# A change to a kernel

A Trainium2 kernel in raw Bass. Each change is traced through the code before it is run; then its result is given, and at the end why.

## The inputs

From the reference program:

~~~python
kernel_name = 'mk_flamingo_gated_d1_seqx_r4_ce8df3'
~~~

The reference program's inputs, by name, type and shape:

~~~text
x: float32 [4, 512, 512]
ctx_1024: float32 [4, 512, 256]
g_xattn: float32 [1]
g_ffn: float32 [1]
L0_xattn_in_proj_w: float32 [512, 256]
L0_xattn_conv_w: float32 [512, 4]
L0_xattn_conv_b: float32 [512]
L0_xattn_x_proj_w: float32 [48, 512]
L0_xattn_dt_proj_w: float32 [512, 16]
L0_xattn_dt_proj_b: float32 [512]
L0_xattn_A_log: float32 [512, 16]
L0_xattn_D: float32 [512]
L0_ffn_gate_w: float32 [16, 512]
L0_ffn_w13: float32 [16, 704, 512]
L0_ffn_w2: float32 [16, 512, 352]
L0_ffn_sw13: float32 [1408, 512]
L0_ffn_sw2: float32 [512, 704]
~~~

## The kernel

This version passes the check below. Parts that the changes do not touch are left out, as marked.

~~~python
from contextlib import ExitStack
import concourse.bass as bass
from concourse import mybir
F32 = mybir.dt.float32
F32R = mybir.dt.float32r
I32 = mybir.dt.int32
U32 = mybir.dt.uint32
ALU = mybir.AluOpType
ACT = mybir.ActivationFunctionType
AX = mybir.AxisListType
P = 128
NB, L, H = 4, 512, 512
DM, DI, DS, DR, DC = 256, 512, 16, 16, 4
J = DI // P
TC = L // P
KC = DM // P
E, TOPK, I = 16, 6, 352
NX = E + 2
HK = H // P
IP = 384
IK = IP // P
WCOLS = HK * 2 * I + IK * H
W2AT = HK * 2 * I
ROW = H + NX + 2
TOKENS = NB * L
TT = TOKENS // P
NS = 2 * TT
ROUTED = TOPK * TT + E
TILES = NS + ROUTED
NT = TILES + 8
NR = E * TT + 16
TC1 = (NB - 1) * TC
SHARE = WCOLS // 2
PEELED = NS - 1
AHEAD = 5
EARLY = 4
DTP, BP, CP, XP = 0, 32, 64, 80
# ... lines 38 to 65 stand in the diff
    late = 2 if kind in ("xlt", "gate") else 1 if kind == "szt" else 0
    return at % 2, (q + late) * USES[at % 2] + at // 2
def batch_steps(work, b):
    first, last = isinstance(b, int) and b < 1, isinstance(b, int) and b >= NB - 1
    scanned = not isinstance(b, int) or 0 <= b < NB
    out = []
    for n in range(DS):
# ... lines 73 to 79 stand in the diff
            elif scanned or (whose == "both" and not (isinstance(b, int) and b < 0)):
                out.append((kind, b, i))
            else:
                out.append(("skip", b, (kind, i)))
    return out
def stage_a(eng, work, handlers, between=None):
    def run(b):
        for kind, q, i in batch_steps(work, b):
            if kind in handlers:
                handlers[kind](q, i)
    run(-1)
    if between:
        between()
    for b in range(NB):
        run(b)
def mamba_moe(nc, x, ctxT, g_x, g_f, inT, convw, convb, xpT, dtwT, dtb, alog, dvec,
              gateT, wall, ident_d, iota_d, tri_d, ones_d, reset_d, steps_d, tile_d, ids_d, trash_d, out):
    rows_d = nc.dram_tensor("token_rows", (TOKENS + P, ROW), F32, kind="Internal").ap()
    acc_d = nc.dram_tensor("sums", (TOKENS + P, H), F32, kind="Internal").ap()
    list_d = nc.dram_tensor("token_lists", (P * NR, 1), I32, kind="Internal").ap()
# ... lines 100 to 102 left out
    rows_v = rows_d[0:TOKENS, :].rearrange("(b c p) h -> b p c h", p=P, c=TC)
    with ExitStack() as ctx:
        def alloc(stack, name, shape, dt=F32):
            return stack.enter_context(nc.sbuf_tensor(name, shape, dt))
        def sem(name):
            return ctx.enter_context(nc.semaphore(name))
        banks = [ctx.enter_context(nc.psum_tensor(f"bank{i}", [P, 512], F32)) for i in range(8)]
        ysum, dbu, misc = banks[0:4], banks[4:6], banks[6:8]
        ident = alloc(ctx, "ident", [P, P])
        sel = alloc(ctx, "sel", [P, E, TT])
        ids = alloc(ctx, "ids", [P, NS], I32)
# ... lines 114 to 116 left out
        reset = alloc(ctx, "reset", [P, E, TT])
        steps = alloc(ctx, "steps", [P, TT])
        tileno = alloc(ctx, "tileno", [P, 2, NT])
        iotab = alloc(ctx, "iotab", [P, E])
        xt = alloc(ctx, "xt", [P, 4, ROW])
        choice = alloc(ctx, "choice", [P, TT, TOPK])
        mem = ExitStack()
        delta0 = alloc(mem, "delta0", [P, J, L])
        duT0 = alloc(mem, "duT0", [P, TC, DI])
# ... lines 126 to 132 stand in the diff
        xd = alloc(mem, "xd", [XP, L])
        dtw = alloc(mem, "dtw", [DR, DI])
        dskm = alloc(mem, "dskm", [P, J, P])
        gt = alloc(mem, "gt", [P, 2, TC, DI])
        dA = alloc(mem, "dA", [P, 8, L])
        crow = alloc(mem, "crow", [P, 4, L])
        delta1 = alloc(mem, "delta1", [P, J, L])
        duT1 = alloc(mem, "duT1", [P, TC, DI])
        u1 = alloc(mem, "u1", [P, J, L])
        hs = alloc(mem, "hs", [P, 4, L])
        hc = alloc(mem, "hc", [P, 4, L])
        xlT = alloc(mem, "xlT", [P, TC, HK, P])
        szT = alloc(mem, "szT", [P, TC, H])
        delta, duT, u = (delta0, delta1), (duT0, duT1), (u0, u1)
# ... lines 147 to 160 left out
        zero = alloc(mem, "zero", [P, ROW])
        xrow = alloc(mem, "xrow", [P, 2, TC, H])
        sz = xt[:, :, 0:L]
# ... lines 164 to 169 left out
        nmr2 = alloc(mem, "nmr2", [P, TC])
        du = alloc(mem, "du", [P, J, L])
        y = du
        btn = alloc(mem, "btn", [P, TC, DS])
        btc = alloc(mem, "btc", [P, TC, DS])
# ... lines 175 to 181 stand in the diff
        sm = alloc(mem, "sm", [P, TC])
        rsm = alloc(mem, "rsm", [P, TC])
# ... lines 184 to 192 stand in the diff
        mem.close()
        wraw = alloc(ctx, "wraw", [P, WCOLS])
        w = alloc(ctx, "w", [P, 4 * WCOLS], F32R)
        sg = alloc(ctx, "sg", [P, 2, I])
        am = alloc(ctx, "am", [P, 2, IP])
        ys = alloc(ctx, "ys", [P, 4, H])
        cc = alloc(ctx, "cc", [P, 2])
        slot = alloc(ctx, "slot", [P, NT])
        xh = alloc(ctx, "xh", [P, 2, H], F32R)
        xl = alloc(ctx, "xl", [P, 2, H], F32R)
        ah = alloc(ctx, "ah", [P, 2, IP], F32R)
        al = alloc(ctx, "al", [P, 2, IP], F32R)
        upto = alloc(ctx, "upto", [P, E, TC1])
        rank = alloc(ctx, "rank", [P, E, TC1])
        ranki = alloc(ctx, "ranki", [P, E, TC1], I32)
        lowi = alloc(ctx, "lowi", [P, E, TC1], I32)
        highi = alloc(ctx, "highi", [P, E, TC1], I32)
        place = alloc(ctx, "place", [P, E, TC1])
# ... lines 211 to 235 left out
        full = [sem("misc_full0"), sem("misc_full1")]
# ... lines 237 to 250 left out
        raised = sem("raised")
# ... lines 252 to 254 left out
        st_done = sem("st_done")
        delta_done = sem("delta_done")
# ... lines 257 to 266 left out
        dskm_done = sem("dskm_done")
        x2_done = sem("x2_done")
        xadd_done = sem("xadd_done")
        bag2_done = sem("bag2_done")
        rstd2_done = sem("rstd2_done")
# ... lines 272 to 277 stand in the diff
        wh_done = sem("wh_done")
        wl_done = sem("wl_done")
        loaded = [sem(f"loaded{i}") for i in range(4)]
        gathered = [sem(f"gathered{i}") for i in range(4)]
# ... lines 282 to 288 stand in the diff
        counts_read = sem("counts_read")
        pos_ready = sem("pos_ready")
        epi_full = sem("epi_full")
        epi_gone = sem("epi_gone")
        listed = sem("listed")
# ... lines 294 to 311 left out
        GATE_STEPS = 15
        N_CONST = 13
        N_PLAN = 7
        def at_least(eng, s, v):
            if isinstance(v, int) and v <= 0:
                return
            eng.wait_ge(s, v)
        waited = {e: sem(f"waited_{e}") for e in ("sp", "act", "dve", "pe", "pool")}
        def apart(eng, s, v, who):
            at_least(eng, s, v)
            if not isinstance(v, int):
                eng.sem_inc(waited[who], 1)
        def through(t, s):
            return 16 * (t // 4 + 1) if isinstance(t, int) else 4 * t + 16 - 4 * s
        def rows_in(eng, t, s, m, who):
            if isinstance(t, int) and t < NS:
                eng.wait_ge(loaded[s], 16 * (t // 4 + 1))
# ... lines 329 to 338 left out
        def _(sp):
# ... lines 340 to 345 left out
            with nc.allow_non_contiguous_dma(reason="per-channel vectors of 512 values"):
                for dst, src in consts:
                    sp.dma_start(dst[:], src).then_inc(const_in, 16)
                sp.wait_ge(zero_done, 1)
                sp.dma_start(rows_d[TOKENS:TOKENS + P, :], zero[:]).then_inc(rows_stored, 16)
                sp.dma_start(acc_d[TOKENS:TOKENS + P, :], zero[:, 0:H]).then_inc(base_stored, 16)
                sp.dma_start(list_d.rearrange("(p t) a -> p (t a)", p=P), trash_d).then_inc(blank_in, 16)
            def load(q, _):
# ... lines 354 to 356 left out
                sp.dma_start(ctxt[:], ctxT[bass.ds(q, 1)].rearrange("a (k p) t -> p (a k) t", p=P)).then_inc(ctx_in, 16)
            def xrow_(q, _):
# ... lines 359 to 361 left out
                sp.dma_start(xrow[:, bass.ds(q % 2, 1)].rearrange("p a c h -> p (a c) h"),
                             x_rows[bass.ds(q, 1)].rearrange("a p c h -> p (a c) h")).then_inc(xrow_in, 16)
            def xproj(q, _):
                bank, m = use("xproj", 0, q)
                apart(sp, gone[bank], m + 1, "sp")
                sp.dma_start(c_d[bass.ds(q, 1)].rearrange("a n t -> (a n) t"), xd[CP:CP + DS, :]).then_inc(cd_stored, 16)
            def c_row(b, n):
                if n == 0:
                    apart(sp, cd_stored, 16 * (b + 1), "sp")
                apart(sp, hc_done, (b * DS + n - 3) * J, "sp")
                src = c_d[bass.ds(b, 1), n, :].rearrange("a t -> (a t)")
                sp.dma_start(crow[:, n % 4, :], src.partition_broadcast(P)).then_inc(crow_in[n % 4], 16)
            def step(b, n):
                if n + 3 < DS:
                    c_row(b, n + 3)
                elif b < NB - 1:
                    c_row(b + 1, n + 3 - DS)
                if b == NB - 1 and n == 2:
                    sp.wait_ge(dA_done, b * DS * J)
                    sp.wait_ge(g_done, b * DS)
                    sp.wait_ge(summed, (b - 1) * DS * J + J)
                    fetch(0)
                if b == NB - 1 and n == DS - 1:
                    bank, m = use("szt", 3, b)
                    sp.wait_ge(full[bank], m + 1)
                    for t in range(4):
                        x_load(t)
                    fetch(1)
# ... lines 390 to 399 stand in the diff
                for dst, src in ((ids[:], ids_d), (tri[:], tri_d), (ones[:], ones_d),
                                 (reset[:], reset_d), (steps[:], steps_d), (tileno[:], tile_d), (iotab[:], iota_d)):
                    sp.dma_start(dst, src).then_inc(plan_in, 16)
            def fetch(e):
# ... lines 404 to 422 stand in the diff
            with sp.Fori(3, NX) as e:
                fetch(e)
            sp.wait_ge(meta_ready, 2)
            tiles = tiles_but_12(sp) + 12
            for s in range(4):
                apart(sp, added[s], 4 * tiles, "sp")
            sp.dma_start(out.rearrange("b s h -> (b s) h"), acc_d[0:TOKENS, :]).then_inc(copied, 16)
            sp.wait_ge(copied, 16)
        @block.scalar
        def _(act):
# ... lines 433 to 437 left out
            def evacuate(stage, i, q, dst, cols, parts=P):
                bank, m = use(stage, i, q)
                apart(act, full[bank], m + 1, "act")
                nc.scalar.copy(dst, misc[bank][0:parts, 0:cols]).then_inc(gone[bank], 1)
            def rstd_(b, _):
                own = not (isinstance(b, int) and b == NB)
# ... lines 444 to 456 left out
            def inproj(q, j):
                bank, m = use("inproj", j, q)
                act.wait_ge(full[bank], m + 1)
                if j == 0:
                    at_least(act, summed, (q - 2) * DS * J + J)
                nc.scalar.activation(u[q % 2][:, j, :], misc[bank][:], ACT.Copy, scale=cw[:, j, 3:4]).then_inc(tap_done, 1)
# ... lines 463 to 468 left out
            def siluz(b, _):
                apart(act, nmr_done, b + 1, "act")
                if b > 0:
                    bank, m = use("szt", 3, b - 1)
                    act.wait_ge(full[bank], m + 1)
# ... lines 474 to 476 left out
            def xproj(q, _):
                at_least(act, cd_stored, 16 * q)
                if not (isinstance(q, int) and q == 0):
                    bank, m = use("bt", 0, q - 1)
                    act.wait_ge(full[bank], m + 1)
                evacuate("xproj", 0, q, xd[:], L, XP)
            def bt(q, _):
                evacuate("bt", 0, q, btn[:].rearrange("p c n -> p (c n)"), TC * DS)
            def decay(q, j):
# ... lines 486 to 489 left out
                nc.scalar.activation(du[:, j, :], misc[bank][:], ACT.Abs, bias=dtbias[:, j:j + 1]).then_inc(gone[bank], 1)
                act.wait_ge(gone[bank], m + 1)
                nc.scalar.activation(du[:, j, :], du[:, j, :], ACT.Exp, scale=-1.0).then_inc(se_done, 1)
            def softplus(q, _):
                at_least(act, delta_done, J * q)
                for j in range(J):
                    act.wait_ge(se_done, J * q + j + 1)
                    nc.scalar.activation(sw[:, j, :], du[:, j, :], ACT.Ln, bias=one[:]).then_inc(sw_done, 1)
            def norm(b, _):
                act.wait_ge(nmr2_done, b + 1)
                act.wait_ge(rows_stored, 16 * (b + 1))
                for t in range(TC):
                    nc.scalar.activation(rowb[:, t, 0:H], xrow[:, b % 2, t, :], ACT.Identity, bias=nmr2[:, t:t + 1],
                                         scale=rstd2[:, t:t + 1]).then_inc(norm_done, 1)
            def dut(q, j):
                bank, m = use("dut", j, q)
                apart(act, full[bank], m + 1, "act")
                nc.scalar.copy(duT[q % 2][:, :, j * P:(j + 1) * P],
                               misc[bank][:].rearrange("p (c t) -> p c t", t=P)).then_inc(gone[bank], 1)
            def szt(b, t):
                bank, m = use("szt", t, b)
                act.wait_ge(full[bank], m + 1)
                at_least(act, y_done, TC * (b - 1) + t + 1)
                nc.scalar.activation(szT[:, t, :], misc[bank][:], ACT.Copy, scale=tgx[:, 0:1]).then_inc(gone[bank], 1)
                act.sem_inc(szt_done, 1)
            def step(b, n):
# ... lines 516 to 533 left out
                if b == NB - 1 and n == 7:
                    act.wait_ge(delta_done, J * NB)
                    act.wait_ge(summed, (b - 1) * DS * J + J)
                    split_high(0, 0)
            def xlt(b, t):
                evacuate("xlt", t, b, xlT[:, t, :, :].rearrange("p k m -> p (k m)"), H)
            def gate(b, _):
                bank, m = use("gate", 0, b)
                act.wait_ge(gone[bank], m + 1)
                nc.scalar.activation(ex[:], lgs[:], ACT.Exp).then_inc(exp_done, 1)
# ... lines 544 to 617 left out
        def _(pool):
            def step(b, n):
                pool.wait_ge(crow_in[n % 4], 16 * (b * (DS // 4) + n // 4 + 1))
                for j in range(J):
                    i = (b * DS + n) * J + j
                    pool.wait_ge(scanned, i + 1)
                    at_least(pool, summed, i - 3)
                    nc.gpsimd.tensor_tensor(hc[:, j, :], hs[:, j, :], crow[:, n % 4, :], ALU.mult).then_inc(hc_done, 1)
                if b == NB - 1 and n >= 8:
                    if n == 8:
                        pool.wait_ge(wh_done, 2)
                        pool.wait_ge(delta_done, J * NB)
# ... lines 630 to 632 left out
            def low_piece(e, k, pieces):
                size, base = WCOLS // pieces, (e % 2) * 2 * WCOLS
                at = k * size
                low = nc.gpsimd.tensor_tensor(w[:, base + WCOLS + at:base + WCOLS + at + size], wraw[:, at:at + size],
                                              w[:, base + at:base + at + size], ALU.subtract)
                if k == pieces - 1:
                    low.then_inc(wl_done, 1)
            def x2_(b, t):
                pool.wait_ge(y_done, TC * b + t + 1)
                nc.gpsimd.tensor_tensor(xrow[:, b % 2, t, :], y[:, t, :], xrow[:, b % 2, t, :], ALU.add).then_inc(xadd_done, 1)
# ... lines 643 to 648 stand in the diff
                apart(pool, wh_done, 2 * (e + 1), "pool")
                nc.gpsimd.tensor_tensor(columns(w, at + WCOLS, WCOLS), wraw[:], columns(w, at, WCOLS), ALU.subtract).then_inc(wl_done, 1)
            def gather(t, s):
                apart(pool, xt_turned, t - 3, "pool")
                apart(pool, cc_done, t - 3, "pool")
                apart(pool, gid_done, t + 1, "pool")
                pool.indirect_dma_start(xt[:, s, :], None, rows_d[:, :],
                                        bass.IndirectOffsetOnAxis(ap=gid[:, s:s + 1], axis=0)).then_inc(gathered[s], 16)
# ... lines 657 to 659 left out
            def add(t, s):
                apart(pool, ys_done, t + 1, "pool")
                which = ids[:, t:t + 1] if isinstance(t, int) and t < NS else aid[:, s:s + 1]
                if not (isinstance(t, int) and t < NS):
                    apart(pool, aid_done, t + 1, "pool")
                pool.indirect_dma_start(acc_d[:, :], bass.IndirectOffsetOnAxis(ap=which, axis=0), ys[:, s, :], None,
                                        compute_op=ALU.add).then_inc(added[s], 16)
            def list_tokens(i):
# ... lines 668 to 671 left out
                if i == TC1 * TOPK // 4:
                    pool.wait_ge(pos_ready, 2)
                for c in range(4 * i, 4 * i + 4):
                    chunk = c % TC1 if c < TC1 * TOPK else TC1 + (c - TC1 * TOPK) % TC
                    pool.indirect_dma_start(list_d[:, :], bass.IndirectOffsetOnAxis(ap=posi[:, c:c + 1], axis=0),
                                            ids[:, chunk:chunk + 1], None).then_inc(listed, 16)
            def next_weights(t):
                e = pool.value_load(meta[0:1, 2, bass.ds(t, 1)], min_val=0, max_val=NX - 1)
                with pool.If(e > 0):
                    split_low(e)
            def expert_starts(t, k):
                first = pool.value_load(meta[0:1, 3, bass.ds(t, 1)], min_val=0, max_val=1)
                with pool.If(first > 0):
                    all_added(t, k)
            for t in range(TC):
                x2_(NB - 1, t)
# ... lines 688 to 693 stand in the diff
                    split_low(2)
                    all_added(t, 0)
                if t == TC1:
                    pool.wait_ge(base_stored, 16 * (NB + 1))
                add(t, t % 4)
# ... lines 699 to 702 left out
                if t + 1 < TT * TOPK // 4:
                    list_tokens(t + 1)
                elif t + 1 == TT * TOPK // 4:
                    pool.wait_ge(listed, 16 * TOPK * TT)
# ... lines 707 to 709 left out
            with pool.Fori(0, groups - 2) as i:
                for k in range(4):
                    t = 4 * i + NS + k
                    gather(t + AHEAD, (k + AHEAD) % 4)
                    next_weights(t)
                    expert_starts(t, k)
                    add(t, k)
            rest = tiles_but_12(pool) + 4
            for k in range(8):
                if k + AHEAD < 8:
                    gather(rest + k + AHEAD, (k + AHEAD) % 4)
                next_weights(rest + k)
                expert_starts(rest + k, k % 4)
                add(rest + k, k % 4)
        @block.vector
        def _(dve):
            nc.vector.memset(eps[:], LN_EPS)
            nc.vector.memset(one[:], 1.0).then_inc(setup_dve, 1)
# ... lines 728 to 733 stand in the diff
            dve.wait_ge(setup_dve, 3)
            nc.vector.tensor_scalar(rowb[:, :, H:H + 2], rowb[:, :, H:H + 2], tgf[:, 0:1], None,
                                    ALU.mult).then_inc(setup_dve, 1)
            def stats(q, _):
                apart(dve, xrow_in, 16 * (q + 1), "dve")
                if not (isinstance(q, int) and q == 0):
                    apart(dve, siluz_done, J * q, "dve")
                for c in range(TC):
                    nc.vector.bn_stats(bst[:, c, :], xrow[:, bass.ds(q % 2, 1), c, :].rearrange("p a h -> p (a h)")).then_inc(bst_done, 1)
# ... lines 743 to 746 left out
            def nmr_(b, _):
                if b > 0:
                    dve.wait_ge(rstd2_done, b)
                    at_least(dve, norm_done, TC * (b - 1))
                    nc.vector.scalar_tensor_tensor(out=nmr2[:], in0=bag2[:, :, 0], scalar=-1.0, in1=rstd2[:],
                                                   op0=ALU.mult, op1=ALU.mult).then_inc(nmr2_done, 1)
                if b < NB:
                    dve.wait_ge(rstd_done, b + 1)
                    nc.vector.scalar_tensor_tensor(out=nmr[:], in0=bag[:, :, 0], scalar=-1.0, in1=rstd[:],
                                                   op0=ALU.mult, op1=ALU.mult).then_inc(nmr_done, 1)
            def inproj(q, j):
                bank, m = use("inproj", j, q)
                dve.wait_ge(tap_done, J * q + j + 1)
                uj = u[q % 2][:, j, :]
                for k in (2, 1, 0):
                    late = 3 - k
                    if late > 1:
                        dve.wait_ge(conv_done, 2 * (J * q + j) + late - 1)
                    nc.vector.scalar_tensor_tensor(out=uj[:, late:L], in0=misc[bank][:, 0:L - late], scalar=cw[:, j, k:k + 1],
                                                   in1=uj[:, late:L], op0=ALU.mult, op1=ALU.add).then_inc(conv_done if k else gone[bank], 1)
            def row(a, q, j):
                return a[:, bass.ds(q % 2, 1), j, :].rearrange("p a t -> p (a t)")
            def dt(q, j):
                bank, m = use("dt", j, q)
                if j == 0:
                    if not (isinstance(q, int) and q < 2):
                        apart(dve, dA_done, (q - 1) * DS * J, "dve")
                dve.wait_ge(full[bank], m + 1)
                nc.vector.tensor_scalar(delta[q % 2][:, j, :], misc[bank][:], dtbias[:, j:j + 1], 0.0, ALU.add, ALU.max).then_inc(floor_done, 1)
            def delta_(q, j):
# ... lines 777 to 787 stand in the diff
            def step(b, n):
                for j in range(J):
                    i = (b * DS + n) * J + j
                    dve.wait_ge(dA_done, i + 1)
                    dve.wait_ge(turned, i + 1)
                    at_least(dve, hc_done, i - 3)
                    nc.vector.tensor_tensor_scan(hs[:, j, :], dA[:, 4 * (n % 2) + j, :], dbu[j % 2][:], 0.0,
                                                 ALU.mult, ALU.add).then_inc(scanned, 1)
            def y_(b, _):
                if b == NB - 1:
                    bank, m = use("szt", 3, b)
                else:
                    bank, m = use("dut", 3, b + 1)
                dve.wait_ge(full[bank], m + 1)
                bank, m = use("szt", 3, b)
                dve.wait_ge(gone[bank], m + 1)
                dve.wait_ge(summed, (b + 1) * DS * J)
                for t in range(TC):
                    nc.vector.tensor_tensor(y[:, t, :], ysum[t][:], szT[:, t, :], ALU.mult).then_inc(y_done, 1)
            def x2_(b, t):
                dve.wait_ge(xadd_done, TC * b + t + 1)
                nc.vector.bn_stats(bst2[:, t, :], row(xrow, b, t)).then_inc(x2_done, 1)
# ... lines 810 to 814 left out
            def gate(b, part):
                last = b == NB - 1
                done = [(0, 1, 7)[part]]
                steps = GATE_STEPS * b
                def chained(ins):
                    ins.then_inc(gate_step, 1)
                    done[0] += 1
                    apart(dve, gate_step, steps + done[0], "dve")
                if part == 0:
                    bank, m = use("gate", 0, b)
                    at = banks[6] if last else misc[bank]
                    logits = at[:, 0:TC * E].rearrange("p (c e) -> p c e", e=E)
                    if last:
                        dve.wait_ge(epi_full, TC + 1)
                    else:
                        dve.wait_ge(full[bank], m + 1)
                    chained(nc.vector.tensor_reduce(mx[:], logits, AX.X, ALU.max))
                    nc.vector.tensor_tensor(lgs[:], logits, mx[:].unsqueeze(2).to_broadcast([P, TC, E]),
                                            ALU.subtract).then_inc(epi_gone if last else gone[bank], 1)
                    return
                if part == 2:
                    gate_late(b, chained)
                    assert done[0] == GATE_STEPS
                    return
                dve.wait_ge(exp_done, b + 1)
                chained(nc.vector.tensor_reduce(sm[:], ex[:], AX.X, ALU.add))
                chained(nc.vector.reciprocal(rsm[:], sm[:]))
                chained(nc.vector.tensor_tensor(sc[:], ex[:], rsm[:].unsqueeze(2).to_broadcast([P, TC, E]), ALU.mult))
                for t in range(TC):
                    ins = nc.vector.max(m8[:, t, :], sc[:, t, :])
                chained(ins)
# ... lines 846 to 866 stand in the diff
            def chained(ins):
                ins.then_inc(plan_step, 1)
                steps_done[0] += 1
                dve.wait_ge(plan_step, steps_done[0])
            def rank_tokens(part):
                chunks, at = (TC1, TC)[part], (0, TC1)[part]
                before = banks[6][:, 0:E * chunks].rearrange("p (e c) -> p e c", c=chunks)
                total = banks[6][:, E * TC1:E * (TC1 + chunks)].rearrange("p (e c) -> p e c", c=chunks)
                sums, ranks = upto[:, :, 0:chunks], rank[:, :, 0:chunks]
# ... lines 876 to 879 left out
                for e in range(E):
                    ins = nc.vector.tensor_tensor_scan(upto[:, e, 0:chunks], reset[:, e, 0:chunks], rank[:, e, 0:chunks], 0.0, ALU.mult, ALU.add)
                chained(ins)
                chained(nc.vector.tensor_tensor(ranks, sums, ranks, ALU.subtract))
                if part == 1:
                    chained(nc.vector.tensor_tensor(ranks, ranks, count_e[:].unsqueeze(2).to_broadcast([P, E, chunks]), ALU.add))
                nc.vector.tensor_tensor(ranki[:, :, 0:chunks], ranks, before, ALU.add).then_inc(counts_read, 1)
# ... lines 887 to 892 left out
            def place_tokens(part):
                chunks = (TC1, TC)[part]
# ... lines 895 to 899 left out
            def match_choices(part):
                chunks, at = (TC1, TC)[part], (0, TC1)[part]
# ... lines 902 to 905 left out
            def place_choices(part):
                chunks, at = (TC1, TC)[part], (0, TC1)[part]
                chained(nc.vector.tensor_reduce(posf[:, 0:chunks], eqb[:, 0:chunks], AX.X, ALU.add))
                nc.vector.tensor_copy(posi[:, at * TOPK:(at + chunks) * TOPK].rearrange("p (k c) -> p c k", c=chunks),
                                      posf[:, 0:chunks]).then_inc(pos_ready, 1)
# ... lines 911 to 931 left out
            def fill_table():
# ... lines 933 to 942 left out
                nc.vector.scalar_tensor_tensor(out=meta[:, 2, :], in0=slot[:], scalar=1.0, in1=fresh[:],
                                               op0=ALU.add, op1=ALU.mult).then_inc(meta_ready, 1)
            def x_low(t, s):
                dve.wait_ge(xh_done, t + 1)
                at_least(dve, up_done, t - 1)
                nc.vector.tensor_tensor(xl[:, s, :], banks[4][:], xh[:, s, :], ALU.subtract).then_inc(xl_done, 1)
            def take_weight(t, s4, m=None):
# ... lines 950 to 955 left out
                nc.vector.tensor_copy(cc[:, s4 % 2:s4 % 2 + 1], xt[:, s4, H - 1 + e:H + e] if isinstance(e, int) else xt[:, s4, bass.ds(H - 1 + e, 1)]).then_inc(cc_done, 1)
            def ids_column(t):
                return dve.value_load(meta[0:1, 4, bass.ds(t, 1)], min_val=0, max_val=NR - 1)
            def gather_ids(t, s4):
                nc.vector.tensor_copy(gid[:, s4:s4 + 1], lists[:, bass.ds(ids_column(t), 1)]).then_inc(gid_done, 1)
            def add_ids(t, s4):
                apart(dve, added[s4], through(t - 4, s4), "dve")
                nc.vector.tensor_copy(aid[:, s4:s4 + 1], lists[:, bass.ds(ids_column(t), 1)]).then_inc(aid_done, 1)
            def multiply(t, s):
# ... lines 965 to 967 left out
                nc.vector.scalar_tensor_tensor(out=am[:, s, 0:I], in0=sg[:, s, :], scalar=cc[:, s:s + 1],
                                               in1=banks[1 + 2 * s][:, 0:I], op0=ALU.mult, op1=ALU.mult).then_inc(am_done, 1)
            def a_low(t, s):
                dve.wait_ge(ah_done, t + 1)
                at_least(dve, down_done, t - 1)
                nc.vector.tensor_tensor(al[:, s, :], banks[5][:, 0:IP], ah[:, s, :], ALU.subtract).then_inc(al_done, 1)
# ... lines 974 to 1005 left out
            for t in range(1, PEELED):
                if t + AHEAD == NS:
                    dve.wait_ge(ids_in, 16)
                    dve.sem_inc(gid_done, NS)
                    dve.sem_inc(aid_done, NS)
# ... lines 1011 to 1050 left out
        def _(pe):
            pe.wait_ge(const_in, 16 * N_CONST)
            def claim(stage, i, q, held=False):
                bank, m = use(stage, i, q)
                if held:
                    apart(pe, gone[bank], m, "pe")
                else:
                    at_least(pe, gone[bank], m)
                return misc[bank], full[bank]
            def inproj(q, j):
                pe.wait_ge(ctx_in, 16 * (q + 1))
                bank, done = claim("inproj", j, q)
                for k in range(KC):
                    mm = nc.tensor.matmul(bank[:], inw[:, k, j * P:(j + 1) * P], ctxt[:, k, :], start=k == 0, stop=k == KC - 1)
                mm.then_inc(done, 1)
            def xproj(q, _):
                pe.wait_ge(silu_done, J * (q + 1))
                bank, done = claim("xproj", 0, q)
                for k in range(J):
                    mm = nc.tensor.matmul(bank[0:XP, :], xpw[:, k, :], u[q % 2][:, k, :],
                                          start=k == 0, stop=k == J - 1)
                mm.then_inc(done, 1)
            def dt(q, j):
# ... lines 1074 to 1076 left out
                bank, done = claim("dt", j, q)
                nc.tensor.matmul(bank[:], dtw[:, j * P:(j + 1) * P], xd[DTP:DTP + DR, :], start=True, stop=True).then_inc(done, 1)
            def bt(q, _):
                bank, done = claim("bt", 0, q, True)
                if not (isinstance(q, int) and q == 0):
                    apart(pe, btc_done, q, "pe")
                for t in range(TC):
                    mm = nc.tensor.transpose(bank[:, t * DS:(t + 1) * DS], xd[BP:BP + DS, t * P:(t + 1) * P], ident[BP:BP + DS, BP:BP + DS])
                mm.then_inc(done, 1)
            def dut(q, j):
                pe.wait_ge(du_done, J * q + j + 1)
                bank, done = claim("dut", j, q)
                for t in range(TC):
                    mm = nc.tensor.transpose(bank[:, t * P:(t + 1) * P], du[:, j, t * P:(t + 1) * P], ident[:])
                mm.then_inc(done, 1)
            def add_product(b, n, j):
# ... lines 1093 to 1100 left out
                for t in range(TC):
                    mm = nc.tensor.matmul(ysum[t][:, cols], hc[:, j, t * P:(t + 1) * P], ident[:], start=False, stop=n == DS - 1,
                                          is_transpose=True, skip_group_check=True)
                mm.then_inc(summed, 1)
            def step(b, n):
                before = (b, n - 1) if n else None if isinstance(b, int) and b == 0 else (b - 1, DS - 1)
                pe.wait_ge(g_done, b * DS + n + 1)
                for j in range(J):
                    at_least(pe, scanned, (b * DS + n) * J + j - 1)
                    for t in range(TC):
                        mm = nc.tensor.transpose(dbu[j % 2][:, t * P:(t + 1) * P], gt[:, n % 2, t, j * P:(j + 1) * P], ident[:])
                    mm.then_inc(turned, 1)
                    if before:
                        add_product(*before, j)
            def skip(q, which):
                kind, i = which
                bank, m = use(kind, i, q)
                at_least(pe, gone[bank], m)
                pe.sem_inc(full[bank], 1)
                pe.sem_inc(gone[bank], 1)
            def szt(b, t):
                pe.wait_ge(siluz_done, J * (b + 1))
                bank, done = claim("szt", t, b)
                for j in range(J):
                    mm = nc.tensor.transpose(bank[:, j * P:(j + 1) * P], sz[:, j, t * P:(t + 1) * P], ident[:])
                mm.then_inc(done, 1)
            def xlt(b, t):
                pe.wait_ge(norm_done, TC * b + t + 1)
                bank, done = claim("xlt", t, b)
                for k in range(HK):
                    mm = nc.tensor.transpose(bank[:, k * P:(k + 1) * P], rowb[:, t, k * P:(k + 1) * P], ident[:])
                mm.then_inc(done, 1)
# ... lines 1133 to 1146 stand in the diff
                    pe.wait_ge(gone[0], (NB + 1) * USES[0])
# ... lines 1148 to 1154 stand in the diff
                pe.wait_ge(norm_done, TC * (NB - 1) + t + 1)
                if t == 0:
                    pe.wait_ge(counts_read, 1)
                else:
                    pe.wait_ge(epi_gone, t)
                for k in range(HK):
                    mm = nc.tensor.transpose(banks[6][:, k * P:(k + 1) * P], rowb[:, t, k * P:(k + 1) * P], ident[:])
                mm.then_inc(epi_full, 1)
            def last_gate():
                pe.wait_ge(epi_gone, TC)
                for t in range(TC):
                    for k in range(HK):
                        mm = nc.tensor.matmul(banks[6][:, t * E:(t + 1) * E], xlT[:, t, k, :], gw[:, k, :],
                                              start=k == 0, stop=k == HK - 1)
                mm.then_inc(epi_full, 1)
            def turn_x(t, s, m=None):
# ... lines 1171 to 1174 left out
                for k in range(HK):
                    mm = nc.tensor.transpose(banks[4][:, k * P:(k + 1) * P], xt[:, s, k * P:(k + 1) * P], ident[:])
                mm.then_inc(xt_turned, 1)
            def up(t, s, chunks, off):
# ... lines 1179 to 1182 left out
                for k in chunks:
                    high, low = xh[:, s, k * P:(k + 1) * P], xl[:, s, k * P:(k + 1) * P]
                    for n, (xx, ww) in enumerate(((high, 0), (high, WCOLS), (low, 0))):
                        first, last = k == 0 and n == 0, k == HK - 1 and n == 2
                        nc.tensor.matmul(gate_bank[:, 0:I], xx, columns(w, off + ww + k * 2 * I, I), start=first, stop=last)
                        mm = nc.tensor.matmul(up_bank[:, 0:I], xx, columns(w, off + ww + k * 2 * I + I, I), start=first, stop=last)
                if chunks[-1] == HK - 1:
                    mm.then_inc(up_done, 1)
            def turn_a(t, s):
                pe.wait_ge(am_done, t + 1)
                at_least(pe, al_done, t)
                for k in range(IK):
                    mm = nc.tensor.transpose(banks[5][:, k * P:(k + 1) * P], am[:, s, k * P:(k + 1) * P], ident[:])
                mm.then_inc(am_turned, 1)
            def down(t, s, off):
# ... lines 1198 to 1201 left out
                for k in range(IK):
                    high, low = ah[:, s, k * P:(k + 1) * P], al[:, s, k * P:(k + 1) * P]
                    for n, (aa, ww) in enumerate(((high, 0), (high, WCOLS), (low, 0))):
                        mm = nc.tensor.matmul(banks[7][:], aa, columns(w, off + ww + W2AT + k * H, H),
                                              start=k == 0 and n == 0, stop=k == IK - 1 and n == 2)
                mm.then_inc(down_done, 1)
# ... lines 1208 to 1295 left out
~~~

## The check

Each version is built for the chip and then run in the instruction-level simulator with its race detector on. The run must end, and the outputs must be finite and agree with the reference within bounds. A version can fail by a data race, a semaphore race, a deadlock, NaN or inf, wrong values, a read of memory that it has not written, or a refusal by the build. The simulator fills memory that was never written with NaN and refuses most reads of bytes that still belong to an earlier tile.

## Change 1, to the kernel above

~~~diff
--- before.py
+++ after.py
@@ -38,28 +38,28 @@
 LN_EPS = 1e-5
 PE_WORK = {0: [("inproj", "pre", 0), ("inproj", "pre", 1)], 2: [("inproj", "pre", 2)], 4: [("inproj", "pre", 3)],
            6: [("xlt", "epi", 0), ("xlt", "epi", 1)], 7: [("xlt", "epi", 2), ("xlt", "epi", 3)],
-           8: [("xproj", "pre", 0), ("gate", "epi", 0)], 9: [("dt", "pre", 0), ("dt", "pre", 1)],
-           10: [("dt", "pre", 2), ("dt", "pre", 3)], 11: [("bt", "pre", 0), ("szt", "own", 0)],
-           12: [("szt", "own", 1), ("szt", "own", 2)], 13: [("szt", "own", 3), ("dut", "pre", 0)],
+           8: [("xproj", "pre", 0)], 9: [("dt", "pre", 0), ("dt", "pre", 1)],
+           10: [("dt", "pre", 2), ("dt", "pre", 3), ("gate", "epi", 0)], 11: [("gate2", "epi", 0), ("bt", "pre", 0)],
+           12: [("szt", "own", 0), ("szt", "own", 1)], 13: [("szt", "own", 2), ("szt", "own", 3), ("dut", "pre", 0)],
            14: [("dut", "pre", 1), ("dut", "pre", 2)], 15: [("dut", "pre", 3)]}
 ACT_WORK = {1: [("inproj", "pre", 0), ("inproj", "pre", 1)], 3: [("inproj", "pre", 2)], 4: [("rstd", "both", 0)],
             5: [("inproj", "pre", 3), ("norm", "epi", 0)], 6: [("silu", "pre", 0), ("siluz", "own", 0)],
             7: [("xlt", "epi", 0), ("xlt", "epi", 1)], 8: [("xlt", "epi", 2), ("xlt", "epi", 3)],
-            9: [("xproj", "pre", 0), ("gate", "epi", 0)], 10: [("decay", "pre", 0), ("decay", "pre", 1)],
+            9: [("xproj", "pre", 0)], 10: [("decay", "pre", 0), ("decay", "pre", 1)],
             11: [("decay", "pre", 2), ("decay", "pre", 3), ("softplus", "pre", 0)],
-            12: [("bt", "pre", 0), ("szt", "own", 0)], 13: [("szt", "own", 1), ("szt", "own", 2)],
-            14: [("szt", "own", 3), ("dut", "pre", 0)], 15: [("dut", "pre", 1), ("dut", "pre", 2), ("dut", "pre", 3)]}
+            12: [("bt", "pre", 0)], 13: [("szt", "own", 0), ("gate", "epi", 0), ("szt", "own", 1)],
+            14: [("szt", "own", 2), ("szt", "own", 3), ("dut", "pre", 0)], 15: [("dut", "pre", 1), ("dut", "pre", 2), ("dut", "pre", 3)]}
 DVE_WORK = {0: [("y", "epi", 0)], 1: [("inproj", "pre", 0)], 2: [("x2", "epi", 0), ("x2", "epi", 1), ("inproj", "pre", 1)],
             3: [("x2", "epi", 2), ("x2", "epi", 3), ("stats2", "epi", 0)], 4: [("inproj", "pre", 2), ("nmr", "both", 0)],
-            5: [("inproj", "pre", 3)], 9: [("gate", "epi", 0), ("dt", "pre", 0), ("dt", "pre", 1)],
-            10: [("dt", "pre", 2), ("dt", "pre", 3), ("gate", "epi", 1)], 11: [("gate", "epi", 2)],
-            12: [("delta", "pre", 0)], 13: [("delta", "pre", 1), ("delta", "pre", 2)], 14: [("delta", "pre", 3)],
-            15: [("stats", "pre", 0)]}
+            5: [("inproj", "pre", 3)], 6: [("gate", "late", 1)], 7: [("gate", "late", 2)],
+            9: [("dt", "pre", 0), ("dt", "pre", 1)], 10: [("dt", "pre", 2), ("dt", "pre", 3)],
+            11: [("gate", "epi", 0), ("stats", "pre", 0)], 12: [("delta", "pre", 0)],
+            13: [("delta", "pre", 1), ("delta", "pre", 2), ("gate", "end", 1)], 14: [("delta", "pre", 3), ("gate", "end", 2)]}
 POOL_WORK = {1: [("x2", "epi", 0), ("x2", "epi", 1)], 2: [("x2", "epi", 2), ("x2", "epi", 3)],
              11: [("delta", "pre", 0), ("delta", "pre", 1)], 12: [("delta", "pre", 2), ("delta", "pre", 3)]}
-SP_WORK = {0: [("load", "pre", 0)], 3: [("x2", "epi", 0)], 8: [("xrow", "pre", 0)], 10: [("xproj", "pre", 0)],
-           13: [("gate", "epi", 0)]}
-BANK_USES = [(kind, i) for n in sorted(PE_WORK) for kind, whose, i in PE_WORK[n]]
+SP_WORK = {0: [("load", "pre", 0)], 3: [("x2", "epi", 0)], 6: [("rows", "epi", 0), ("xrow", "pre", 0)], 9: [("weights", "late", 0)],
+           10: [("xproj", "pre", 0)], 15: [("weights", "end", 0)]}
+BANK_USES = [(kind, i) for n in sorted(PE_WORK) for kind, whose, i in PE_WORK[n] if kind != "gate2"]
 USES = tuple(len(BANK_USES[k::2]) for k in range(2))
 def use(kind, i, q):
     at = BANK_USES.index((kind, i))
@@ -73,7 +73,15 @@
         if scanned:
             out.append(("step", b, n))
         for kind, whose, i in work.get(n, ()):
-            if whose == "pre":
+            if whose == "late":
+                if b >= 2:
+                    out.append((kind, b - 2, i))
+            elif whose == "end":
+                if b == NB - 1:
+                    out.append((kind, b - 1, i))
+            elif kind == "gate2" and first:
+                continue
+            elif whose == "pre":
                 out.append(("skip" if last else kind, b + 1, (kind, i) if last else i))
             elif whose == "epi":
                 out.append(("skip" if first else kind, b - 1, (kind, i) if first else i))
@@ -126,7 +134,7 @@
         u0 = alloc(mem, "u0", [P, J, L])
         sw = alloc(mem, "sw", [P, J, L])
         st1 = alloc(mem, "st1", [P, L])
-        st2 = alloc(mem, "st2", [P, L])
+        spare = alloc(mem, "spare", [P, L])
         ctxt = alloc(mem, "ctxt", [P, KC, L])
         inw = alloc(mem, "inw", [P, KC, DI])
         xpw = alloc(mem, "xpw", [P, J, XP])
@@ -175,7 +183,8 @@
         bst2 = alloc(mem, "bst2", [P, TC, 6])
         bag2 = alloc(mem, "bag2", [P, TC, 2])
         rstd2 = alloc(mem, "rstd2", [P, TC])
-        rowb = alloc(mem, "rowb", [P, TC, ROW])
+        rowb = alloc(mem, "rowb", [P, TC, H + 2])
+        wts = alloc(mem, "wts", [P, TC, ROW - H - 2])
         mx = alloc(mem, "mx", [P, TC])
         lgs = alloc(mem, "lgs", [P, TC, E])
         ex = alloc(mem, "ex", [P, TC, E])
@@ -184,9 +193,7 @@
         sc = alloc(mem, "sc", [P, TC, E])
         m8 = alloc(mem, "m8", [P, TC, 8])
         ix = alloc(mem, "ix", [P, TC, 8], U32)
-        ixf = alloc(mem, "ixf", [P, TC, 8])
         eq = alloc(mem, "eq", [P, TC, E, TOPK])
-        mask = alloc(mem, "mask", [P, TC, E])
         s6 = alloc(mem, "s6", [P, TC])
         r6 = alloc(mem, "r6", [P, TC])
         r6g = alloc(mem, "r6g", [P, TC])
@@ -272,6 +279,7 @@
         norm_done = sem("norm_done")
         base_stored = sem("base_stored")
         rows_stored = sem("rows_stored")
+        wts_stored = sem("wts_stored")
         gate_step = sem("gate_step")
         exp_done = sem("exp_done")
         raw_in = sem("raw_in")
@@ -282,7 +290,6 @@
         zero_done = sem("zero_done")
         blank_in = sem("blank_in")
         plan_in = sem("plan_in")
-        sel_done = sem("sel_done")
         counted = sem("counted")
         plan_step = sem("plan_step")
         meta_ready = sem("meta_ready")
@@ -390,10 +397,12 @@
             def x2(b, _):
                 apart(sp, xadd_done, TC * (b + 1), "sp")
                 sp.dma_start(acc_v[bass.ds(b, 1)].rearrange("a p c h -> p (a c) h"), xrow[:, bass.ds(b % 2, 1)].rearrange("p a c h -> p (a c) h")).then_inc(base_stored, 16)
-            def gate(b, _):
-                apart(sp, gate_step, GATE_STEPS * (b + 1), "sp")
-                apart(sp, norm_done, TC * (b + 1), "sp")
-                sp.dma_start(rows_v[bass.ds(b, 1)].rearrange("a p c h -> p (a c) h"), rowb[:]).then_inc(rows_stored, 16)
+            def rows(b, _):
+                sp.wait_ge(norm_done, TC * (b + 1))
+                sp.dma_start(rows_v[b, :, :, 0:H + 2], rowb[:]).then_inc(rows_stored, 16)
+            def weights(b, _):
+                sp.wait_ge(gate_step, GATE_STEPS * (b + 1))
+                sp.dma_start(rows_v[b, :, :, H + 2:ROW], wts[:]).then_inc(wts_stored, 16)
             def first_rows():
                 for n in range(3):
                     c_row(0, n)
@@ -404,19 +413,20 @@
                 at_least(sp, wl_done, e)
                 sp.dma_start(wraw[:], wall[bass.ds(e, 1)].rearrange("a p c -> p (a c)")).then_inc(raw_in, 16)
             def x_load(t):
-                sp.wait_ge(rows_stored, 16 * (NB if t % TT < TC1 else NB + 1))
+                sp.wait_ge(rows_stored, 16 * (t % TT // TC + 2))
                 if t >= 4:
                     sp.wait_ge(xt_turned, t - 3)
                     sp.wait_ge(cc_done, t - 3)
                 at = P * (t % TT)
-                sp.dma_start(xt[:, t % 4, :], rows_d[at:at + P, :]).then_inc(loaded[t % 4], 16)
-            stage_a(sp, SP_WORK, {"load": load, "xrow": xrow_, "xproj": xproj, "step": step, "x2": x2, "gate": gate}, first_rows)
+                sp.dma_start(xt[:, t % 4, 0:H + 2], rows_d[at:at + P, 0:H + 2]).then_inc(loaded[t % 4], 16)
+            stage_a(sp, SP_WORK, {"load": load, "xrow": xrow_, "xproj": xproj, "step": step, "x2": x2, "rows": rows, "weights": weights}, first_rows)
             x2(NB - 1, 0)
             for t in range(4, 10):
                 x_load(t)
-            gate(NB - 1, 0)
+            rows(NB - 1, 0)
             for t in range(10, 20):
                 x_load(t)
+            weights(NB - 1, 0)
             fetch(2)
             for t in range(20, NS):
                 x_load(t)
@@ -643,6 +653,8 @@
             def delta_(q, j):
                 pool.wait_ge(sw_done, J * q + j + 1)
                 nc.gpsimd.tensor_tensor(sw[:, j, :], sw[:, j, :], delta[q % 2][:, j, :], ALU.add).then_inc(raised, 1)
+                pool.wait_ge(raised, 2 * (J * q + j) + 1)
+                nc.gpsimd.tensor_tensor(sw[:, j, :], sw[:, j, :], du[:, j, :], ALU.add).then_inc(raised, 1)
             stage_a(pool, POOL_WORK, {"step": step, "x2": x2_, "delta": delta_})
             def split_low(e):
                 at = (e % 2) * 2 * WCOLS
@@ -688,6 +700,8 @@
             list_tokens(0)
             pool.wait_ge(base_stored, 16 * NB)
             for t in range(NS):
+                if t + AHEAD == NS:
+                    pool.wait_ge(wts_stored, 16 * NB)
                 if t + AHEAD >= NS:
                     gather(t + AHEAD, (t + AHEAD) % 4)
                 if t == TT:
@@ -728,6 +742,7 @@
             dve.wait_ge(setup_act, 3)
             nc.vector.tensor_scalar(aneg[:], aneg[:], -1.0, None, ALU.mult).then_inc(setup_dve, 1)
             nc.vector.memset(zero[:], 0.0).then_inc(zero_done, 1)
+            nc.vector.memset(wts[:], 0.0)
             nc.vector.memset(rowb[:], 1.0).then_inc(setup_dve, 1)
             for j in range(J):
                 nc.vector.tensor_scalar(dskm[:, j, :], ident[:], dsk[:, j:j + 1], None, ALU.mult).then_inc(dskm_done, 1)
@@ -777,11 +792,9 @@
                 i = J * q + j
                 dve.wait_ge(se_done, i + 1)
                 nc.vector.tensor_scalar(st1[:], du[:, j, :], 1.0, -1.0, ALU.add, ALU.add).then_inc(st_done, 1)
-                dve.wait_ge(st_done, 2 * i + 1)
-                nc.vector.tensor_tensor(st2[:], du[:, j, :], st1[:], ALU.subtract).then_inc(st_done, 1)
-                dve.wait_ge(st_done, 2 * i + 2)
-                dve.wait_ge(raised, i + 1)
-                nc.vector.tensor_tensor(delta[q % 2][:, j, :], sw[:, j, :], st2[:], ALU.add).then_inc(delta_done, 1)
+                dve.wait_ge(st_done, i + 1)
+                dve.wait_ge(raised, 2 * (i + 1))
+                nc.vector.tensor_tensor(delta[q % 2][:, j, :], sw[:, j, :], st1[:], ALU.subtract).then_inc(delta_done, 1)
                 dve.wait_ge(delta_done, i + 1)
                 dve.wait_ge(silu_done, i + 1)
                 nc.vector.tensor_tensor(du[:, j, :], delta[q % 2][:, j, :], u[q % 2][:, j, :], ALU.mult).then_inc(du_done, 1)
@@ -846,21 +859,21 @@
                 for t in range(TC):
                     ins = nc.vector.max_index(ix[:, t, :], m8[:, t, :], sc[:, t, :])
                 chained(ins)
-                chained(nc.vector.tensor_copy(ixf[:], ix[:]))
+                chained(nc.vector.tensor_copy(choice[:, b * TC:(b + 1) * TC, :], ix[:, :, 0:TOPK]))
                 assert done[0] == 7
             def gate_late(b, chained):
+                chosen = sel[:, :, b * TC:(b + 1) * TC].rearrange("p e c -> p c e")
                 chained(nc.vector.tensor_tensor(
                     eq[:], iota16[:].unsqueeze(1).unsqueeze(3).to_broadcast([P, TC, E, TOPK]),
-                    ixf[:, :, 0:TOPK].unsqueeze(2).to_broadcast([P, TC, E, TOPK]), ALU.is_equal))
-                chained(nc.vector.tensor_reduce(mask[:], eq[:], AX.X, ALU.add))
-                nc.vector.tensor_copy(sel[:, :, bass.ds(b * TC, TC)].rearrange("p e c -> p c e"), mask[:]).then_inc(sel_done, 1)
-                nc.vector.tensor_copy(choice[:, bass.ds(b * TC, TC), :], ixf[:, :, 0:TOPK]).then_inc(sel_done, 1)
-                chained(nc.vector.tensor_tensor(sc[:], mask[:], sc[:], ALU.mult))
+                    choice[:, b * TC:(b + 1) * TC, :].unsqueeze(2).to_broadcast([P, TC, E, TOPK]), ALU.is_equal))
+                chained(nc.vector.tensor_reduce(chosen, eq[:], AX.X, ALU.add))
+                chained(nc.vector.tensor_tensor(sc[:], chosen, sc[:], ALU.mult))
                 chained(nc.vector.tensor_reduce(s6[:], m8[:, :, 0:TOPK], AX.X, ALU.add))
                 chained(nc.vector.tensor_scalar(s6[:], s6[:], 1e-20, None, ALU.add))
                 chained(nc.vector.reciprocal(r6[:], s6[:]))
                 chained(nc.vector.tensor_scalar(r6g[:], r6[:], tgf[:, 0:1], None, ALU.mult))
-                chained(nc.vector.tensor_tensor(rowb[:, :, H + 2:H + NX], sc[:], r6g[:].unsqueeze(2).to_broadcast([P, TC, E]), ALU.mult))
+                at_least(dve, wts_stored, 16 * b)
+                chained(nc.vector.tensor_tensor(wts[:, :, 0:E], sc[:], r6g[:].unsqueeze(2).to_broadcast([P, TC, E]), ALU.mult))
             stage_a(dve, DVE_WORK, {"stats": stats, "inproj": inproj, "dt": dt, "delta": delta_, "step": step, "y": y_,
                                     "x2": x2_, "nmr": nmr_, "stats2": stats2, "gate": gate})
             steps_done, plan_done = [0], [0]
@@ -1133,14 +1146,19 @@
             def gate(b, _):
                 xb, xm = use("xlt", 3, b)
                 pe.wait_ge(gone[xb], xm + 1)
-                bank, done = claim("gate", 0, b)
-                for t in range(TC):
+                bank, _ = claim("gate", 0, b)
+                gate_tiles(bank, 0)
+            def gate2(b, _):
+                bank, m = use("gate", 0, b)
+                gate_tiles(misc[bank], TC // 2).then_inc(full[bank], 1)
+            def gate_tiles(bank, first):
+                for t in range(first, first + TC // 2):
                     for k in range(HK):
                         mm = nc.tensor.matmul(bank[:, t * E:(t + 1) * E], xlT[:, t, k, :], gw[:, k, :],
                                               start=k == 0, stop=k == HK - 1)
-                mm.then_inc(done, 1)
+                return mm
             stage_a(pe, PE_WORK, {"inproj": inproj, "xproj": xproj, "bt": bt, "dt": dt, "dut": dut, "step": step,
-                                 "szt": szt, "xlt": xlt, "gate": gate, "skip": skip})
+                                 "szt": szt, "xlt": xlt, "gate": gate, "gate2": gate2, "skip": skip})
             def count(part):
                 chunks, at = (TC1, TC)[part], (0, TC1)[part]
                 if part == 0:
@@ -1148,7 +1166,7 @@
                     pe.wait_ge(plan_in, 16 * N_PLAN)
                 else:
                     pe.wait_ge(epi_gone, TC + 1)
-                pe.wait_ge(sel_done, 2 * (at + chunks) // TC)
+                pe.wait_ge(gate_step, GATE_STEPS * ((at + chunks) // TC))
                 nc.tensor.matmul(banks[6][:, 0:E * chunks], tri[:], sel[:, :, at:at + chunks], start=True, stop=True)
                 nc.tensor.matmul(banks[6][:, E * TC1:E * (TC1 + chunks)], ones[:], sel[:, :, at:at + chunks], start=True, stop=True).then_inc(counted, 1)
             def last_xlt(t):
~~~

### Trace

1. Hunks in order.
 - Work tables: "gate" moves to PE n=10, new "gate2" at 11, szt later. DVE gate parts move to "late"/"end", stats from 15 to 11. SP gets rows, weights, and xrow at 6 instead of 8.
 - `batch_steps`: the late, end and gate2 rules.
 - Allocations: `st2` becomes `spare`; `rowb` narrows to H+2; `wts` is added; `ixf` and `mask` go.
 - Semaphores: `wts_stored` in, `sel_done` out.
 - SP: `gate` splits into `rows` and `weights`; `x_load` reads columns 0:H+2 with new waits.
 - Pool: a second add in `delta_`, and a wait on `wts_stored`.
 - DVE: `wts` memset, shorter `delta_`, gate writes `choice` and `sel` directly.
 - PE: gate in two halves; `count` waits `gate_step`.

2. Bank numbering. BANK_USES is inproj 0-3, xlt 4-7, xproj 8, dt 9-12, gate 13, bt 14, szt 15-18, dut 19-22. That is 23 uses, so USES=(12,11) as before, and `(NB + 1) * USES[0]` still fits. Gate2 is excluded, and only it raises `full` for gate. At b=-1 and b=0 gate is a skip that raises `full` and `gone`, and `elif kind == "gate2" and first: continue` stops a second raise. At b=1 gate(0) runs, late=2, pass 2. Counts agree.

3. Do the later slots make PE and ACT wait on each other? Gate (13, bank 1) at PE n=10 needs dt2 (11) gone, which ACT does in decay 2 at n=11, after ACT step 11. dut0 (19) at PE n=13 needs szt2 (17) gone, ACT n=14. So PE after step n waits for ACT step n+1. Two `dA` halves mean dA of n+1 needs scans of n-1; those need turns already issued. `gt` has two slots, and even filling it one step ahead needs only the turns of PE step n, issued before its stage work. ACT's step body is not printed, so this closes on the buffer counts rather than on its lines. szt0 (15) needs gate gone: DVE n=11, after gate2 at PE n=11. No cycle.

4. Gate in two halves. `gate_tiles(bank, 0)` fills columns 0-31, `gate_tiles(misc[bank], 2)` columns 32-63. Each group finishes its four k before the next start flag. The Trainium skill's PSUM page states that the starting matmul clears bits of the bank, not data, so finished columns survive. Between the halves PE writes only dbu and ysum. `xlT` is not overwritten until the next batch's xlt is full, behind gate2 in matmul order.

5. DVE gate order. gate(0,0) at b=1 n=11; gate(0,1),(0,2) at b=2 n=6,7; gate(1,0) at b=2 n=11; gate(1,1),(1,2) at b=3 n=6,7; gate(2,0) n=11; gate(2,1),(2,2) n=13,14. Steps: 1, then 6 to reach 7, then eq, chosen, sc, s6, add, reciprocal, r6g, wts = 8, total 15. The assertion holds. ACT exp of gate(1) overwrites `ex` only after `gone` from gate(1,0), later in DVE order than the chained reads of `ex` for gate(0). `lgs` is rewritten after `exp_done` was waited on. gate(2,1) waits `exp_done` 3, issued at ACT n=13 after szt0, which needs PE n=12: reachable.

6. Who writes `wts`, and when is it reused? `memset(wts[:], 0.0)` has no increment, but the following rowb memset on the same FIFO engine does, and `dve.wait_ge(setup_dve, 3)` covers it. Columns 16, 17 stay zero. weights(0) at b=2 n=9 waits 15; gate(1,2) waits `wts_stored` 16. weights(1) at b=3 n=9 waits 30; gate(2,2) at n=14 waits 32. weights(2) at n=15 waits 45; gate(3,2) waits 48. weights(3) waits 60. Each store is issued after the previous store is complete, so no two share the semaphore in flight.

7. Can `rows_stored` 32 be met by the wrong DMA? The Trainium skill's DMA page warns that in-flight DMAs sharing a semaphore mix their counts. norm(b) waits 16*(b+1), and rows(b) waits norm_done 4*(b+1), so rows(1) is issued after 32 is reached. Tiles 0-3 want 32, 4-7 48, 8-11 64, 12-15 80. rows(3) stands before tiles 10-19, so tile 12 is served. `rowb[:, :, H:H+2]` scaling precedes nmr2 on DVE, which norm waits on, so removing the gate_step wait from rows leaves it ordered.

8. Columns beyond H+1 in `xt` are not loaded for shared tiles. `H - 1 + e` gives H and H+1 for e=1,2. Routed gathers fetch the whole ROW after `wts_stored` 64, at t=27. Row data: gather 32 waits `xt_turned` 29, and tile 28 loaded after 80. The trash row is stored full width. `x_load` may run beside a weights store, but columns 0:514 and 514:532 share no bytes.

9. `delta_`. Pool adds floor, waits `raised` 2i+1, adds `du`; DVE waits 2(i+1), subtracts st1. For i=0: 1 then 2; for i=15: 31 then 32. `du` is overwritten by DVE only after that wait. Algebra: ln + floor + du - st1, the same sum in another order, with rounding of the same relative size. The st1 rewrite follows the delta_done wait.

10. Overlays. rowb was 4*532*4=8512 bytes; now 8224 plus wts 288, the same total. `spare` keeps st2's 2048 bytes, and the high part of w (17408 to 34816) ends exactly at st1's end. ACT waits delta_done 16 before split_high, which covers both st1 and sw. ixf and mask shrink only the tail.

11. `sel` and `choice`. tensor_reduce writes `chosen`, a strided fp32 SBUF view; `choice` takes a U32 to fp32 copy, both chained. `count` waits 15*(12//4)=45 and 60, exactly after the writes for batches 0-2 and 3.

12. Moved loads. xrow(b+1) at SP n=6 follows rows(b-1), which waited for norm's reads of that slot; its own waits are left out. stats at DVE n=11 waits xrow_in and siluz_done from n=6; bag was read by nmr(b) at n=4. x_load(19) precedes weights(3), but gate(3) formerly finished before tile 10 was loaded, so it needs no later tile.

13. Forecast: no failing line found. The riskiest new access is the gather of weight columns now stored separately, closed by `pool.wait_ge(wts_stored, 16 * NB)`. The residual risk is in ACT's unprinted step and xrow's unprinted waits. A pass is expected.

Verdict before the run: it passes the check (chance of passing: 82 in 100).

### Result

The version passed the check. It also gave the right result on a Trainium2 chip.

## Why change 1 passed

A near version produced NaN or inf:

~~~text
NonfiniteError: token_rows has 2304 nan elements, 3.3834586466165413%
~~~

From that version to this one:

~~~diff
--- before.py
+++ after.py
@@ -419,5 +419,5 @@
                     sp.wait_ge(cc_done, t - 3)
                 at = P * (t % TT)
-                sp.dma_start(xt[:, t % 4, :], rows_d[at:at + P, :]).then_inc(loaded[t % 4], 16)
+                sp.dma_start(xt[:, t % 4, 0:H + 2], rows_d[at:at + P, 0:H + 2]).then_inc(loaded[t % 4], 16)
             stage_a(sp, SP_WORK, {"load": load, "xrow": xrow_, "xproj": xproj, "step": step, "x2": x2, "rows": rows, "weights": weights}, first_rows)
             x2(NB - 1, 0)
~~~

The near version breaks at the shared-expert load. Row columns 0 to 513 and the weight block, columns 514 to 531 (16 routed weights and two columns that stay zero), are now stored by two DMAs, and of their two semaphores `x_load` waits only on `rows_stored`. The weights of batch 3 are issued by `weights(NB - 1, 0)`, after `x_load` of tiles 10 to 19, so tiles 12 to 15 are first loaded before their weights exist in DRAM.

The version holds because `rows_d[at:at + P, 0:H + 2]` reads only what `rows` stored. The full row is fetched later by `gather`, after `pool.wait_ge(wts_stored, 16 * NB)`, when all four weight stores have landed.

The near version loaded `rows_d[at:at + P, :]`. Its message counts 2304 NaN elements, which is 128 rows times 18 columns, out of 128 × 532 = 68096, 3.38%. That is the weight block of one tile. The tile is not named; likely it is tile 12, whose early read follows from SP's program order. The kernel before the change was safe because `gate` stored whole rows under `rows_stored`.

The deciding rule comes from the code and the message: a load may read only columns whose store its wait covers.

The trace in hindsight. The forecast was right. Step 8 decided it: shared tiles need no column past H+1, full rows are gathered after `wts_stored` reaches 64 at t=27, and columns 0:514 and 514:532 share no bytes. It passed quickly over the narrowed load: step 12 notes that `x_load(19)` precedes `weights(3)`, but the trace does not draw from it that tiles 12 to 15 are loaded before their weights are stored; the near version shows that this was the point. Step 3 rested on ACT's unprinted step body, step 8's e=1,2 on the unprinted lines of `take_weight`, and step 12 on xrow's unprinted waits; the pass settles these for the simulator, and the chip's right result supports them.

To carry over. When one DRAM row store is split into two with separate semaphores, check for every reader of that row that its waits cover, directly or through other engines' waits, the store of every column it reads.
